# A change to a kernel

A Trainium2 kernel in raw Bass. Each change is traced through the code before it is run; then its result is given, and at the end why.

## The inputs

From the reference program:

~~~python
kernel_name = 'mk_gnn_resnorm_d1_gnn_r8_3a8f78'
_drawn_inputs = setup_inputs
def setup_inputs(seed: int=0):
    np.random.seed(seed)
    _w = jnp.asarray
    def _rec_inputs():
        import jax
        import jax.numpy as jnp
        _gk = jax.random.key(seed)
        x = -8.776e-05 + 1 * jax.random.normal(jax.random.fold_in(_gk, 1), (6250, 256), jnp.float32)
        _s = jax.random.randint(jax.random.fold_in(_gk, 2), (100000,), 0, 6250, jnp.int32)
        _d = jax.random.randint(jax.random.fold_in(_gk, 3), (100000,), 0, 6250, jnp.int32)
        _loop = jnp.arange(6250, dtype=jnp.int32)
        src = jnp.concatenate([_s, _d, _loop])
        dst = jnp.concatenate([_d, _s, _loop])
        _o = jnp.argsort(dst, stable=True)
        src = src[_o]
        dst = dst[_o]
        edge_type_16 = jax.random.randint(jax.random.fold_in(_gk, 12), (206250,), 0, 16, jnp.int32)
        edge_weight1 = jax.random.uniform(jax.random.fold_in(_gk, 13), (206250, 1), jnp.float32, 0.0, 0.999998)
        return (x, src, dst, edge_type_16, edge_weight1)
    x, src, dst, edge_type_16, edge_weight1 = _rec_inputs()
    def _L0_gnn_setup():
        import jax, jax.numpy as jnp
        import numpy as np
        N_NODES = 2500
        N_EDGES = 40000
        NUM_RELS = 16
        IN_FEAT = 256
        OUT_FEAT = 256
        key = jax.random.key(seed)
        k_h, k_w, k_n, k_s, k_d, k_r = jax.random.split(key, 6)
        h = jax.random.normal(k_h, (N_NODES, IN_FEAT), dtype=jnp.float32)
        weight = jax.random.normal(k_w, (NUM_RELS, IN_FEAT, OUT_FEAT), dtype=jnp.float32)
        norm = jax.random.uniform(k_n, (N_EDGES, 1), dtype=jnp.float32)
        src = jax.random.randint(k_s, (N_EDGES,), 0, N_NODES, dtype=jnp.int32)
        dst = jax.random.randint(k_d, (N_EDGES,), 0, N_NODES, dtype=jnp.int32)
        rel_type = jax.random.randint(k_r, (N_EDGES,), 0, NUM_RELS, dtype=jnp.int32)
        return {'h': h, 'weight': weight, 'norm': norm, 'src': src, 'dst': dst, 'rel_type': rel_type}
    _L0_gnn_all = _L0_gnn_setup()
    _L0_gnn_in = {k: v for k, v in _L0_gnn_all.items() if k in ('weight',)}
    del _L0_gnn_all
    return {'x': x, 'src': src, 'dst': dst, 'edge_type_16': edge_type_16, 'edge_weight1': edge_weight1, 'L0_gnn_weight': _L0_gnn_in['weight']}
def setup_inputs(seed=0):
    import zlib
    import numpy as np
    out = dict(_drawn_inputs(seed))
    spreads = {}
    factors = {}
    for name, (base, spread) in spreads.items():
        noise = np.random.default_rng([zlib.crc32(name.encode()), seed]).standard_normal(out[name].shape)
        drawn = base * np.exp(spread * noise) if base else spread * noise
        out[name] = jnp.asarray(drawn.astype(out[name].dtype))
    for name, factor in factors.items():
        out[name] = (out[name] * factor).astype(out[name].dtype)
    return out
~~~

## The kernel

This version passes the check below. Parts that the changes do not touch are left out, as marked.

~~~python
from contextlib import ExitStack
from math import ceil, sqrt
import concourse.bass as bass
from concourse import mybir
ALU = mybir.AluOpType
ACT = mybir.ActivationFunctionType
AX_X = mybir.AxisListType.X
F32 = mybir.dt.float32
F32R = mybir.dt.float32r
I32 = mybir.dt.int32
P = 128
EPS = 1e-5
SB = 128
UNIT = 4
SPREAD = 3.9
def windows(nodes, edges):
    degree = edges / nodes
    sigma = sqrt(degree)
    tiles = ceil((degree * SB + SPREAD * sigma * sqrt(SB)) / P)
    spans = []
    for b in range(0, SB, UNIT):
        first = degree * b - SPREAD * sigma * sqrt(b)
# ... lines 23 to 25 left out
    for t in range(tiles):
        units = [b for b, (first, last) in enumerate(spans) if first <= t <= last]
        found.append((UNIT * units[0], UNIT * (units[-1] + 1)))
    return found
def build(nc, x, src, dst, rel, norm, weight, out):
    N, F = x.shape
    E = src.shape[0]
    R = weight.shape[0]
    KH = F // P
    NB = ceil(N / SB)
    LAST = N - (NB - 1) * SB
    WIN = windows(N, E)
    CT = len(WIN)
    CE = CT * P
    WMAX = max(end - first for first, end in WIN) * R
    GN = 512 // R
    GROUPS = SB // GN
    OPEN = 2
    RING = 10
    BATCH = 7
    SROW = 330
    SROWS = E // SROW
    SP_ = 125
    SC = SROWS // SP_
    TAIL = 2 * CE
    PAD_DST = 1 << 19
    assert NB % 2 == 1 and 2 * CT % RING == 0 and CT % BATCH == 0 and GROUPS % OPEN == 0
    assert SROWS * SROW == E and SP_ * SC == SROWS and NB <= P and TAIL <= E
    group_tiles = []
    for g in range(GROUPS):
        hit = [t for t, (first, end) in enumerate(WIN) if first < (g + 1) * GN and end > g * GN]
        group_tiles.append((hit[0], hit[-1]))
    EVAC_LAG = 5
    PREPARE = (1, 2, 4, 6, 8, 12)
    PREPARE_0 = tuple(t + 19 for t in PREPARE)
    SEEK_ROW, SEEK_GATHER, SEEK_EDGE, SEEK_TURN, SEEK_TABLE = 2, 5, 10, 11, 13
    OPTIONAL = (CT - 2, CT - 1)
    CONFIRM = 3
    PRODUCT_FROM = 4
    NORM_AT = 10
    products_after = []
    done_products = 0
    for t in range(CT):
        upto = 0 if t < PRODUCT_FROM else ceil(KH * R * (t - PRODUCT_FROM + 1) / (CT - PRODUCT_FROM))
        products_after.append(upto - done_products)
        done_products = upto
    ET = 125
    NT = E // ET
    NR = 125
    NN = N // NR
    assert NT * ET == E and NN * NR == N and KH * P == F and ET <= P
    acc = nc.dram_tensor("acc", [N, F], F32, kind="Internal").ap()
    tail = nc.dram_tensor("tail", [4, TAIL + CE], I32, kind="Internal").ap()
    norm_i = norm.rearrange("e a -> (e a)").bitcast(I32)
    with ExitStack() as ctx:
        def sb(name, shape, dt=F32):
            return ctx.enter_context(nc.sbuf_tensor(name, shape, dt))
        def sem(name):
            return ctx.enter_context(nc.semaphore(name))
        w_sb = sb("w_sb", [P, R, KH, F])
        ident = sb("ident", [P, P])
        earlier = sb("earlier", [P, P])
        rel_iota = sb("rel_iota", [P, R])
        eps_col = sb("eps_col", [P, 1])
        ones = sb("ones", [P, 1])
        bound_row = sb("bound_row", [P, NB])
        bound_col = sb("bound_col", [P, 1])
        sample_i = sb("sample_i", [P, SC], I32)
        sample = sb("sample", [P, SC])
        below = sb("below", [P, SC, NB])
        hit_row = sb("hit_row", [P, 1])
# ... lines 97 to 105 left out
        rawf = sb("rawf", [CT, 3, P])
        meta = sb("meta", [P, 2, 4, CT])
        idx = sb("idx", [P, 2, CT], I32)
        key_a = sb("key_a", [P, CT])
        key = sb("key", [P, 2, CT])
        key_in = sb("key_in", [P, CT])
        key_hit = sb("key_hit", [P, CT])
        late_hits = sb("late_hits", [1, 2, len(OPTIONAL)], I32)
        hits = sb("hits", [P, 1])
        total = sb("total", [P, 1])
        win_base = sb("win_base", [P, CT])
        win_width = sb("win_width", [P, CT])
        block_base = sb("block_base", [P, NB + 1])
        col_iota = sb("col_iota", [P, WMAX])
        rows = sb("rows", [P, CT, F])
        hi = sb("hi", [P, RING, F], F32R)
        lo = sb("lo", [P, RING, F], F32R)
        onehot = sb("onehot", [P, RING, WMAX], F32R)
        a_sb = sb("a_sb", [P, 2, KH, R, SB])
        xr = sb("xr", [P, F])
        z = sb("z", [P, F])
        z_stat = sb("z_stat", [P, 6])
        z_mv = sb("z_mv", [P, 2])
        z_std = sb("z_std", [P, 1])
        z_rstd = sb("z_rstd", [P, 1])
        z_out = sb("z_out", [P, F])
        flag_f = sb("flag_f", [1, 1])
        flag_i = sb("flag_i", [1, 1], I32)
        g_src = sb("g_src", [P, 1], I32)
        g_dst = sb("g_dst", [P, 1], I32)
        g_rel = sb("g_rel", [P, 1], I32)
        g_norm = sb("g_norm", [P, 1])
        g_dstf = sb("g_dstf", [P, 1])
        g_relf = sb("g_relf", [P, 1])
        g_dstw = sb("g_dstw", [P, P])
        g_rows = sb("g_rows", [P, F])
        g_cur = sb("g_cur", [P, F])
        g_msg = sb("g_msg", [P, F])
        g_msgT = sb("g_msgT", [P, KH, P])
        g_mask = sb("g_mask", [P, R])
        g_y = sb("g_y", [P, F])
# ... lines 147 to 156 left out
        ps_a = ctx.enter_context(nc.psum_tensor("ps_a", [P, OPEN, KH, GN * R], F32))
        ps_m = ctx.enter_context(nc.psum_tensor("ps_m", [P, 512], F32))
        ps_f = ctx.enter_context(nc.psum_tensor("ps_f", [P, 512], F32))
        ps_z = ctx.enter_context(nc.psum_tensor("ps_z", [P, 2, 512], F32))
        ps_t = ps_m[:, 0:KH * P].rearrange("p (k e) -> p k e", k=KH)
        ps_d = ps_z[:, 1, 0:P]
        ps_r = ps_a[:, :, 0, :]
        ps_s = ps_z[:, 0, 0:F]
        s_w = sem("s_w")
        s_const = sem("s_const")
        s_acc = sem("s_acc")
# ... lines 168 to 204 left out
        s_hi = sem("s_hi")
        s_lo = sem("s_lo")
        s_tile = sem("s_tile")
        s_evac = sem("s_evac")
        s_prod = sem("s_prod")
        s_xr = sem("s_xr")
# ... lines 211 to 216 left out
        s_flag = sem("s_flag")
        s_total = sem("s_total")
        s_totalt = sem("s_totalt")
        s_go = sem("s_go")
        s_k = sem("s_k")
        s_base = sem("s_base")
        s_width = sem("s_width")
        s_ones = sem("s_ones")
        s_late = sem("s_late")
        s_late_hits = sem("s_late_hits")
        s_hitsum = sem("s_hitsum")
        s_rows = [sem(f"s_rows{t}") for t in range(CT)]
        block = ctx.enter_context(nc.Block())
        G = slice(0, ET)
        def at(b, per, more):
            u, k = b
            return k * per + more if u is None else u * (2 * per) + (k * per + more)
        def wait(eng, s, b, per, more):
            if b[0] is None and at(b, per, more) <= 0:
                return
            eng.wait_ge(s, at(b, per, more))
        def blocks(eng, one):
            one((None, 0), True, False, False)
            one((None, 1), True, True, False)
            one((None, 2), True, True, True)
            with eng.Fori(1, (NB - 1) // 2) as u:
                one((u, 1), True, True, True)
                one((u, 2), True, True, True)
            one((None, NB), False, True, True)
            one((None, NB + 1), False, False, True)
        def ring_slot(b, t):
            return (b[1] * CT + t) % RING
        def fast_sync(sp):
            def load_edges(b, first, arrays):
                if isinstance(b, int):
                    if b > 0:
                        sp.wait_ge(s_split, b)
                        sp.wait_ge(s_rawt, b)
                for a, v in enumerate(arrays):
                    sp.dma_start(raw[:, a, :], v[bass.ds(first, CE)].rearrange("(j p) -> j p", p=P)).then_inc(s_raw, 16)
            edges = (src, dst, rel, norm_i)
            tails = [tail[a, :] for a in range(4)]
            load_edges(0, 0, edges)
            sp.dma_start(sample_i[0:SP_, :], dst.rearrange("(p c e) -> p c e", c=SC, e=SROW)[:, :, 0],
                         allow_slow_non_contiguous=True).then_inc(s_sample, 16)
            sp.dma_start(xr[:, :], x[0:SB, :]).then_inc(s_xr, 16)
            sp.wait_ge(s_table, 1)
            load_edges(1, sp.value_load(first_i[0:1, 1:2], min_val=0, max_val=E - CE), edges)
            sp.dma_start(w_sb[:, :, :, :], weight.rearrange("r (k p) n -> p r k n", p=P)).then_inc(s_w, 16)
            for a, v in enumerate(edges):
                sp.dma_start(tail[a, 0:TAIL].rearrange("(p e) -> p e", p=64),
                             v[E - TAIL:E].rearrange("(p e) -> p e", p=64)).then_inc(s_tail, 16)
            sp.wait_ge(s_padset, 2)
            for a in range(4):
                sp.dma_start(tail[a, TAIL:TAIL + CE].rearrange("(p e) -> p e", p=64),
                             pad_i[:, int(a == 1), :]).then_inc(s_tail, 16)
            load_edges(2, sp.value_load(first_i[0:1, 2:3], min_val=0, max_val=E - CE), edges)
            with sp.Fori(1, NB - 3) as b:
                sp.wait_ge(s_split, b + 2)
                sp.wait_ge(s_rawt, b + 2)
                sp.sem_inc(s_tick, 1)
                load_edges(None, sp.value_load(first_i[0:1, bass.ds(b + 2, 1)], min_val=0, max_val=E - CE), edges)
                sp.wait_ge(s_z, b)
                sp.sem_inc(s_tick, 1)
                sp.dma_start(out[bass.ds(b * SB - SB, SB), :], z_out[:, :]).then_inc(s_out, 16)
                sp.dma_start(xr[:, :], x[bass.ds(b * SB, SB), :]).then_inc(s_xr, 16)
            for b in range(NB - 3, NB):
                if b == NB - 3:
                    sp.wait_ge(s_tail, 8 * 16)
                    load_edges(NB - 1, sp.value_load(first_i[0:1, NB - 1:NB], min_val=0, max_val=TAIL), tails)
                if b == NB - 2:
                    load_edges(NB, TAIL, tails)
                sp.wait_ge(s_z, b)
                rows_of = min(SB, N - b * SB)
                sp.dma_start(out[(b - 1) * SB:b * SB, :], z_out[:, :]).then_inc(s_out, 16)
                sp.dma_start(xr[0:rows_of, :], x[b * SB:b * SB + rows_of, :]).then_inc(s_xr, 16)
            sp.wait_ge(s_z, NB)
            sp.dma_start(out[(NB - 1) * SB:N, :], z_out[0:LAST, :]).then_inc(s_out, 16)
            sp.wait_ge(s_out, NB * 16)
        def fast_pool(pool):
            pool.memset(ident[:, :], 0.0).then_inc(s_const, 1)
            pool.iota(bound_row[:, :], [[SB, NB]], base=0, channel_multiplier=0,
                      allow_small_or_imprecise_dtypes=True).then_inc(s_const, 1)
            pool.iota(bound_col[:, :], [[0, 1]], base=0, channel_multiplier=SB,
                      allow_small_or_imprecise_dtypes=True).then_inc(s_const, 1)
            pool.wait_ge(s_const, 3)
            pool.affine_select(out=ident[:, :], in_=ident[:, :], compare_op=ALU.not_equal, fill=1.0,
                               base=0, pattern=[[-1, P]], channel_multiplier=1).then_inc(s_const, 1)
            pool.memset(pad_i[:, 0, :], 0).then_inc(s_padset, 1)
            pool.memset(pad_i[:, 1, :], PAD_DST).then_inc(s_padset, 1)
            pool.iota(block_base[:, :], [[SB * R, NB + 1]], base=0, channel_multiplier=0,
                      allow_small_or_imprecise_dtypes=True).then_inc(s_const, 1)
            pool.iota(col_iota[:, :], [[1, WMAX]], base=0, channel_multiplier=0,
                      allow_small_or_imprecise_dtypes=True).then_inc(s_const, 1)
            for width, t0, t1 in runs([(end - first) * R for first, end in WIN]):
                pool.memset(win_width[:, t0:t1], float(width)).then_inc(s_width, 1)
            gathered = [pool.alloc_register(f"gathered{t}") for t in OPTIONAL]
            last_row = pool.to_reg(N - 1)
            def gather(b, t):
                pool.indirect_dma_start(rows[:, t, :], None, x,
                                        bass.IndirectOffsetOnAxis(ap=idx[:, b[1] % 2, t:t + 1], axis=0),
                                        bounds_check=last_row, oob_is_err=False).then_inc(s_rows[t], 16)
            def confirm():
                for t, count in zip(OPTIONAL, gathered):
                    pool.wait_ge(s_rows[t], count)
                pool.sem_inc(s_late, 1)
            def gather_block(b, sums, products, rows_):
                if not sums:
                    return
                for t in range(CT):
                    if t == 0:
                        wait(pool, s_keys, b, 1, 1)
                    if t % BATCH == 0:
                        wait(pool, s_lo, b, 2 * CT, 2 * (t + BATCH - CT))
                        pool.sem_inc(s_tick, 1)
                    if t == CONFIRM and not (b[0] is None and b[1] == 0):
                        confirm()
                    if b[0] is None and b[1] == 0:
                        if t == SEEK_GATHER:
                            pool.wait_ge(s_hitrow, 1)
                            pool.indirect_dma_start(hit_dst[0:NB, :], None, dst.rearrange("(r e) -> r e", e=SROW),
                                                    bass.IndirectOffsetOnAxis(ap=hit_row_i[0:NB, :], axis=0),
                                                    bounds_check=SROWS - 1, oob_is_err=False).then_inc(s_hit, 16)
                        gather(b, t)
                        if t in OPTIONAL:
# ... lines 342 to 355 left out
        def fast_vector(dve):
            nf = [0]
            def done(ins):
                ins.then_inc(s_f, 1)
                nf[0] += 1
                dve.wait_ge(s_f, nf[0])
            def seek_samples():
                dve.wait_ge(s_sample, 16)
                done(dve.tensor_copy(sample[0:SP_, :], sample_i[0:SP_, :]))
                for c in range(SC):
                    dve.tensor_scalar(below[0:SP_, c, :], bound_row[0:SP_, :], sample[0:SP_, c:c + 1], None,
                                      ALU.is_gt).then_inc(s_seek, 1)
            B = slice(0, NB)
            def seek_row():
                dve.wait_ge(s_seekt, 1)
                done(dve.tensor_scalar(hit_row[B, :], ps_f[B, 0:1], -1.0, 0.0, ALU.add, ALU.max))
                dve.tensor_copy(hit_row_i[B, :], hit_row[B, :]).then_inc(s_hitrow, 1)
            def seek_edge():
                dve.wait_ge(s_hit, 16)
                done(dve.tensor_scalar(hit_cmp[B, :], hit_dst[B, :], bound_col[B, :], None, ALU.is_lt))
                done(dve.reduce_sum(hit_cnt[B, :], hit_cmp[B, :], axis=AX_X))
                dve.scalar_tensor_tensor(out=first_edge[B, :], in0=hit_row[B, :], scalar=float(SROW),
                                         in1=hit_cnt[B, :], op0=ALU.mult, op1=ALU.add).then_inc(s_first, 1)
            def seek_table():
                dve.wait_ge(s_firstt, 1)
                done(dve.tensor_scalar(first_row[0:1, 0:NB - 1], ps_f[0:1, 64:64 + NB - 1], float(E - CE), None,
                                       ALU.min))
                done(dve.tensor_scalar(first_row[0:1, NB - 1:NB], ps_f[0:1, 64 + NB - 1:64 + NB],
                                       float(-(E - TAIL)), 0.0, ALU.add, ALU.max))
                dve.tensor_copy(first_i[0:1, :], first_row[0:1, :]).then_inc(s_table, 1)
            def split_edges(b):
                wait(dve, s_raw, b, 64, 64)
                wait(dve, s_rawt, b, 1, 0)
                dve.tensor_copy(rawf[:, :, :], raw[:, 0:3, :]).then_inc(s_split, 1)
            def keys(b):
                k = b[1] % 2
                wait(dve, s_meta_f, b, 1, 1)
                m = meta[:, k, :, :]
                dve.tensor_copy(idx[:, k, :], m[:, 0, :]).then_inc(s_k, 1)
                dve.scalar_tensor_tensor(out=key_a[:, :], in0=m[:, 1, :], scalar=float(R), in1=m[:, 2, :],
# ... lines 396 to 398 left out
                dve.scalar_tensor_tensor(out=key[:, k, :], in0=key_a[:, :], scalar=base, in1=win_base[:, :],
                                         op0=ALU.subtract, op1=ALU.subtract).then_inc(s_k, 1)
                wait(dve, s_k, b, 6, 3)
                dve.sem_inc(s_keys, 1)
# ... lines 403 to 411 left out
            def convert_hits(b):
                wait(dve, s_hitsum, b, 1, 0)
                dve.tensor_copy(late_hits[0:1, b[1] % 2, :], ps_f[0:1, 300:300 + len(OPTIONAL)]).then_inc(s_late_hits, 1)
            def normalise(b):
                wait(dve, s_prod, b, 1, -1)
                wait(dve, s_xr, b, 16, -16)
                dve.tensor_tensor(z[:, :], xr[:, :], ps_z[:, b[1] % 2, 0:F], ALU.add).then_inc(s_zadd, 1)
                wait(dve, s_zadd, b, 1, -1)
                dve.bn_stats(z_stat[:, :], z[:, :]).then_inc(s_zvar, 1)
                wait(dve, s_zvar, b, 2, -3)
                dve.sem_inc(s_tick, 1)
                dve.bn_aggr(z_mv[:, :], z_stat[:, :]).then_inc(s_zvar, 1)
                wait(dve, s_zstd, b, 1, -1)
                dve.reciprocal(z_rstd[:, :], z_std[:, :]).then_inc(s_go, 1)
                wait(dve, s_go, b, 1, -1)
                wait(dve, s_out, b, 16, -32)
                dve.tensor_scalar(z_out[:, :], z[:, :], z_mv[:, 0:1], z_rstd[:, :],
                                  ALU.subtract, ALU.mult).then_inc(s_z, 1)
            def tile_block(b, sums, products, rows_):
                for t in range(CT):
                    if sums:
                        slot = ring_slot(b, t)
                        if t == prepare(b)[0]:
                            next_edges(split_edges, b)
                        if t == prepare(b)[3]:
                            next_edges(keys, b)
                        if t == prepare(b)[5]:
                            next_edges(convert_hits, b)
                        if not products and t in seek:
                            seek[t]()
                        first, end = WIN[t]
                        wait(dve, s_tile, b, CT, t + 1 - RING)
                        dve.tensor_scalar(onehot[:, slot, 0:(end - first) * R], col_iota[:, 0:(end - first) * R],
                                          key[:, b[1] % 2, t:t + 1], None, ALU.is_equal).then_inc(s_lo, 1)
                        wait(dve, s_hi, b, CT, t + 1)
                        dve.scalar_tensor_tensor(out=lo[:, slot, :], in0=rows[:, t, :], scalar=meta[:, b[1] % 2, 3, t:t + 1],
                                                 in1=hi[:, slot, :].bitcast(F32), op0=ALU.mult,
                                                 op1=ALU.subtract).then_inc(s_lo, 1)
                    if rows_ and t == NORM_AT:
                        normalise(b)
            for base, t0, t1 in runs([first * R for first, _ in WIN]):
                dve.memset(win_base[:, t0:t1], float(base)).then_inc(s_base, 1)
            dve.memset(total[:, :], 0.0).then_inc(s_base, 1)
            dve.memset(ones[:, :], 1.0).then_inc(s_ones, 1)
            dve.memset(eps_col[:, :], EPS).then_inc(s_ones, 1)
            split_edges((None, 0))
            dve.wait_ge(s_base, len(runs([first for first, _ in WIN])) + 1)
            dve.wait_ge(s_width, len(runs([end - first for first, end in WIN])))
            dve.wait_ge(s_const, 6)
            keys((None, 0))
# ... lines 462 to 471 left out
        def runs(values):
            starts = [n for n, v in enumerate(values) if n == 0 or v != values[n - 1]]
            return [(values[n], n, m) for n, m in zip(starts, starts[1:] + [len(values)])]
        def prepare(b):
            return PREPARE_0 if b[0] is None and b[1] == 0 else PREPARE
        def next_edges(step, b):
            step((b[0], b[1] + 1))
        def fast_scalar(act):
            def copy_edges(b):
                k = b[1] % 2
                wait(act, s_rawt, b, 1, 1)
                wait(act, s_lo, b, 2 * CT, -2 * CT)
                act.activation(meta[:, k, :, :], ps_m[:, 0:4 * CT].rearrange("p (a t) -> p a t", a=4),
                               ACT.Copy).then_inc(s_meta_f, 1)
            def evacuate(b, g):
                wait(act, s_tile, b, CT, group_tiles[g][1] + 1)
                if g == 0:
                    wait(act, s_prod, b, 1, -1)
                for h in range(KH):
                    act.activation(a_sb[:, b[1] % 2, h, :, g * GN:(g + 1) * GN],
                                   ps_a[:, g % OPEN, h, :].rearrange("p (n r) -> p r n", r=R),
                                   ACT.Copy).then_inc(s_evac, 1)
            def tile_block(b, sums, products, rows_):
                for t in range(CT):
                    if sums:
                        if t == prepare(b)[2]:
                            next_edges(copy_edges, b)
                        slot = ring_slot(b, t)
                        if t in OPTIONAL:
                            wait(act, s_late, b, 1, 1)
                        else:
                            wait(act, s_rows[t], b, 16, 16)
                        wait(act, s_tile, b, CT, t + 1 - RING)
                        if t == 0:
                            wait(act, s_meta_f, b, 1, 1)
                        act.activation(hi[:, slot, :], rows[:, t, :], ACT.Copy,
                                       scale=meta[:, b[1] % 2, 3, t:t + 1]).then_inc(s_hi, 1)
                    for g in range(GROUPS):
                        due = group_tiles[g][1] + EVAC_LAG
                        if sums and t == due:
                            evacuate(b, g)
                        if products and t == due - CT:
                            evacuate((b[0], b[1] - 1), g)
                    if rows_ and t == NORM_AT:
                        if b[0] is None and b[1] == 2:
                            act.wait_ge(s_ones, 2)
                        wait(act, s_zvar, b, 2, -2)
                        act.activation(z_std[:, :], z_mv[:, 1:2], ACT.Sqrt, bias=eps_col[:, :]).then_inc(s_zstd, 1)
            copy_edges((None, 0))
            blocks(act, tile_block)
        def fast_tensor(pe):
            def seek_count():
                pe.wait_ge(s_ones, 2)
                pe.wait_ge(s_seek, SC)
                for c in range(SC):
                    ins = pe.matmul(ps_f[0:NB, 0:1], below[0:SP_, c, :], ones[0:SP_, :], start=c == 0,
                                    stop=c == SC - 1)
                ins.then_inc(s_seekt, 1)
            def seek_turn():
                pe.wait_ge(s_first, 1)
                pe.transpose(ps_f[0:1, 64:64 + NB], first_edge[0:NB, :], ident[0:NB, 0:NB]).then_inc(s_firstt, 1)
            def sum_hits(b):
                wait(pe, s_k, b, 6, 5)
                wait(pe, s_late_hits, b, 1, -1)
                pe.matmul(ps_f[0:1, 300:300 + len(OPTIONAL)], ones[:, :], key_hit[:, OPTIONAL[0]:OPTIONAL[-1] + 1],
                          start=True, stop=True).then_inc(s_hitsum, 1)
            def turn_edges(b):
                wait(pe, s_split, b, 1, 1)
                wait(pe, s_meta_f, b, 1, 0)
                pe.sem_inc(s_tick, 1)
                for a in range(4):
                    v = rawf[:, a, :] if a < 3 else raw[:, a, :].bitcast(F32)
                    ins = pe.transpose(ps_m[:, a * CT:(a + 1) * CT], v, ident[0:CT, 0:CT])
                ins.then_inc(s_rawt, 1)
            def product(b, n):
                r, h = n // KH, n % KH
                if n == 0:
                    if b[0] is None and b[1] == 1:
                        pe.wait_ge(s_w, 16)
                    wait(pe, s_evac, b, GROUPS * KH, 0)
                    wait(pe, s_zadd, b, 1, -2)
                ins = pe.matmul(ps_z[:, (b[1] + 1) % 2, 0:F], a_sb[:, (b[1] + 1) % 2, h, r, :], w_sb[:, r, h, :],
                                start=n == 0, stop=n == KH * R - 1)
                if n == KH * R - 1:
                    ins.then_inc(s_prod, 1)
            def tile_block(b, sums, products, rows_):
                n = 0
                for t in range(CT):
                    if sums:
                        slot = ring_slot(b, t)
                        if t == prepare(b)[1]:
                            next_edges(turn_edges, b)
                        if t == prepare(b)[4]:
                            next_edges(sum_hits, b)
                        if t == SEEK_TURN and not products:
                            seek_turn()
                        wait(pe, s_lo, b, 2 * CT, 2 * t + 2)
                        first, end = WIN[t]
                        groups = [g for g in range(GROUPS) if first < (g + 1) * GN and end > g * GN]
                        for g in groups:
                            if group_tiles[g][0] == t:
                                wait(pe, s_evac, b, GROUPS * KH, KH * (g + 1 - OPEN))
                        for h in range(KH):
                            for part in (hi, lo):
                                for g in groups:
                                    begin, stop = max(first, g * GN), min(end, (g + 1) * GN)
                                    opens = group_tiles[g][0] == t and part is hi
                                    ins = pe.matmul(
                                        ps_a[:, g % OPEN, h, (begin - g * GN) * R:(stop - g * GN) * R],
                                        part[:, slot, h * P:(h + 1) * P],
                                        onehot[:, slot, (begin - first) * R:(stop - first) * R],
                                        start=opens, stop=False, skip_group_check=True)
                        ins.then_inc(s_tile, 1)
                    if products:
                        for _ in range(products_after[t]):
                            product(b, n)
                            n += 1
            pe.wait_ge(s_const, 4)
            turn_edges((None, 0))
            seek_count()
            blocks(pe, tile_block)
            pe.wait_ge(s_totalt, 1)
            pe.matmul(ps_f[0:1, 256:257], total[:, :], ones[:, :], start=True, stop=True).then_inc(s_flag, 1)
        def uncounted(eng):
            eng.wait_ge(s_flag, 3)
            return eng.value_load(flag_i[0:1, 0:1], min_val=0, max_val=1)
        def general_sync(sp):
            sp.dma_start(acc, x).then_inc(s_acc, 16)
            sp.wait_ge(s_start, 1)
            sp.wait_ge(s_acc, 16)
            with sp.Fori(0, NT) as i:
                sp.wait_ge(s_free, i + 1)
                sp.sem_inc(s_tick, 1)
                at = bass.ds(i * ET, ET)
                sp.dma_start(g_src[G, :], src[at].rearrange("(p a) -> p a", a=1)).then_inc(s_meta, 16)
                sp.dma_start(g_dst[G, :], dst[at].rearrange("(p a) -> p a", a=1)).then_inc(s_meta, 16)
                sp.dma_start(g_rel[G, :], rel[at].rearrange("(p a) -> p a", a=1)).then_inc(s_meta, 16)
                sp.dma_start(g_norm[G, :], norm[at, :]).then_inc(s_meta, 16)
            sp.wait_ge(s_free, NT + 1)
            with sp.Fori(0, NN) as t:
                sp.dma_start(g_rows[0:NR, :], acc[bass.ds(t * NR, NR), :]).then_inc(s_nin, 16)
                sp.wait_ge(s_nout, t + 1)
                sp.sem_inc(s_tick, 1)
                sp.dma_start(out[bass.ds(t * NR, NR), :], n_out[0:NR, :]).then_inc(s_nst, 16)
                sp.wait_ge(s_nst, t * 16 + 16)
                sp.sem_inc(s_tick, 1)
        def general_pool(pool):
# ... lines 619 to 628 left out
            with pool.Fori(0, NT) as i:
                pool.wait_ge(s_meta, i * 64 + 64)
                pool.sem_inc(s_tick, 1)
                pool.indirect_dma_start(g_rows[G, :], None, x, bass.IndirectOffsetOnAxis(ap=g_src[G, :], axis=0),
                                        bounds_check=last_row, oob_is_err=False).then_inc(s_row, 16)
                pool.indirect_dma_start(g_cur[G, :], None, acc, bass.IndirectOffsetOnAxis(ap=g_dst[G, :], axis=0),
                                        bounds_check=last_row, oob_is_err=False).then_inc(s_cur, 16)
                pool.wait_ge(s_upd, i + 1)
                pool.sem_inc(s_tick, 1)
                pool.indirect_dma_start(acc, bass.IndirectOffsetOnAxis(ap=g_toi[G, :], axis=0), g_cur[G, :], None,
                                        bounds_check=last_row, oob_is_err=False).then_inc(s_store, 16)
                pool.wait_ge(s_store, i * 16 + 16)
                pool.sem_inc(s_free, 1)
        def general_vector(dve):
            dve.wait_ge(s_const, 9)
            with dve.Fori(0, NT) as i:
                n = 0
                c = i * 11
                def done(ins):
                    ins.then_inc(s_v, 1)
                dve.wait_ge(s_meta, i * 64 + 64)
                done(dve.tensor_copy(g_dstf[G, :], g_dst[G, :]))
# ... lines 651 to 681 left out
            L = slice(0, NR)
            with dve.Fori(0, NN) as t:
# ... lines 684 to 694 left out
                dve.tensor_scalar(n_out[L, :], g_rows[L, :], n_mv[L, 0:1], n_rstd[L, :],
                                  ALU.subtract, ALU.mult).then_inc(s_v, 1)
                dve.wait_ge(s_v, c + 4)
                dve.sem_inc(s_nout, 1)
        def general_scalar(act):
            with act.Fori(0, NT) as i:
                act.wait_ge(s_tp, i * 3 + 2)
                act.activation(g_msgT[:, :, 0:ET], ps_t[:, :, 0:ET], ACT.Copy).then_inc(s_tc, 1)
            with act.Fori(0, NN) as t:
                act.wait_ge(s_nvar, t + 1)
                act.activation(n_std[0:NR, :], n_mv[0:NR, 1:2], ACT.Sqrt, bias=eps_col[0:NR, :]).then_inc(s_nstd, 1)
        def general_tensor(pe):
            with pe.Fori(0, NT) as i:
                pe.wait_ge(s_v, i * 11 + 5)
                for k in range(KH):
                    pe.transpose(ps_t[:, k, 0:ET], g_msg[G, k * P:(k + 1) * P], ident[G, 0:ET]).then_inc(s_tp, 1)
                pe.transpose(ps_d[G, 0:ET], g_dstw[G, 0:ET], ident[G, 0:ET]).then_inc(s_tp, 1)
                pe.wait_ge(s_tc, i + 1)
                for r in range(R):
                    if r >= 2:
                        pe.wait_ge(s_relu, i * R + r - 1)
                    for k in range(KH):
                        ins = pe.matmul(ps_r[G, r % 2, 0:F], g_msgT[:, k, 0:ET], w_sb[:, r, k, :],
                                        start=k == 0, stop=k == KH - 1)
                    ins.then_inc(s_rel, 1)
                pe.wait_ge(s_relu, i * R + R)
                pe.matmul(ps_s[G, :], g_eq[G, 0:ET], g_y[G, :], start=True, stop=True).then_inc(s_sum, 1)
        @block.sync
        def _(sp):
            fast_sync(sp)
            with sp.If(uncounted(sp) == 1):
                general_sync(sp)
        @block.gpsimd
        def _(pool):
            fast_pool(pool)
            with pool.If(uncounted(pool) == 1):
                general_pool(pool)
        @block.vector
        def _(dve):
            fast_vector(dve)
            with dve.If(uncounted(dve) == 1):
                general_vector(dve)
        @block.scalar
        def _(act):
            fast_scalar(act)
            with act.If(uncounted(act) == 1):
                general_scalar(act)
        @block.tensor
        def _(pe):
            fast_tensor(pe)
            with pe.If(uncounted(pe) == 1):
                general_tensor(pe)
_INS = ["x", "src", "dst", "edge_type_16", "edge_weight1", "L0_gnn_weight"]
def kernel(**inputs):
# ... lines 749 to 753 left out
    for name in _INS:
        a = np.ascontiguousarray(inputs[name])
        arrays[f"in_{name}"] = a
        args.append(nc.dram_tensor(f"in_{name}", a.shape, mybir.dt.from_np(a.dtype), kind="ExternalInput").ap())
    out = nc.dram_tensor("out", inputs["x"].shape, F32, kind="ExternalOutput").ap()
    build(nc, *args, out)
    return run_bass_kernel_spmd(nc, [arrays], core_ids=[0]).results[0]["out"]
~~~

## The check

Each version is built for the chip and then run in the instruction-level simulator with its race detector on. The run must end, and the outputs must be finite and agree with the reference within bounds. A version can fail by a data race, a semaphore race, a deadlock, NaN or inf, wrong values, a read of memory that it has not written, or a refusal by the build. The simulator fills memory that was never written with NaN and refuses most reads of bytes that still belong to an earlier tile. The race detector takes semaphore waits and drains, with what follows from them, as order. Queue order serves between TensorE's matmuls and transposes, except in the row-tile case below; on another engine it does not order a compute instruction's write after an earlier compute instruction's read, whatever the distance. It also counts as data races, when nothing orders them, two engines on one PSUM bank and 32-partition quadrant, reads included; two matmuls from different row tiles of one tiling mode into one bank and quadrant; and two Pool instructions in which different Q7 cores both read or both write the same 16 partitions, the cores being counted from each operand's start partition. A wait on an engine's compute instruction covers its earlier compute instructions. Most reads of SBUF or PSUM bytes last written under another tensor's name are refused, padding included.

## Change 1, to the kernel above

~~~diff
--- before.py
+++ after.py
@@ -42,6 +42,7 @@
     GROUPS = SB // GN
     OPEN = 2
     RING = 10
+    ROWS = 14
     BATCH = 7
     SROW = 330
     SROWS = E // SROW
@@ -49,7 +50,7 @@
     SC = SROWS // SP_
     TAIL = 2 * CE
     PAD_DST = 1 << 19
-    assert NB % 2 == 1 and 2 * CT % RING == 0 and CT % BATCH == 0 and GROUPS % OPEN == 0
+    assert NB % 2 == 1 and 2 * CT % RING == 0 and 2 * CT % ROWS == 0 and ROWS >= 2 * BATCH and CT % BATCH == 0 and GROUPS % OPEN == 0
     assert SROWS * SROW == E and SP_ * SC == SROWS and NB <= P and TAIL <= E
     group_tiles = []
     for g in range(GROUPS):
@@ -59,6 +60,8 @@
     PREPARE = (1, 2, 4, 6, 8, 12)
     PREPARE_0 = tuple(t + 19 for t in PREPARE)
     SEEK_ROW, SEEK_GATHER, SEEK_EDGE, SEEK_TURN, SEEK_TABLE = 2, 5, 10, 11, 13
+    WEIGHTS_AT = {2 * n + 1: n for n in range(R)}
+    WEIGHTS_BEFORE = 6
     OPTIONAL = (CT - 2, CT - 1)
     CONFIRM = 3
     PRODUCT_FROM = 4
@@ -80,9 +83,11 @@
     with ExitStack() as ctx:
         def sb(name, shape, dt=F32):
             return ctx.enter_context(nc.sbuf_tensor(name, shape, dt))
+        fast = ExitStack()
+        def sbf(name, shape, dt=F32):
+            return fast.enter_context(nc.sbuf_tensor(name, shape, dt))
         def sem(name):
             return ctx.enter_context(nc.semaphore(name))
-        w_sb = sb("w_sb", [P, R, KH, F])
         ident = sb("ident", [P, P])
         earlier = sb("earlier", [P, P])
         rel_iota = sb("rel_iota", [P, R])
@@ -117,11 +122,10 @@
         win_width = sb("win_width", [P, CT])
         block_base = sb("block_base", [P, NB + 1])
         col_iota = sb("col_iota", [P, WMAX])
-        rows = sb("rows", [P, CT, F])
+        rows = sb("rows", [P, ROWS, F])
         hi = sb("hi", [P, RING, F], F32R)
         lo = sb("lo", [P, RING, F], F32R)
         onehot = sb("onehot", [P, RING, WMAX], F32R)
-        a_sb = sb("a_sb", [P, 2, KH, R, SB])
         xr = sb("xr", [P, F])
         z = sb("z", [P, F])
         z_stat = sb("z_stat", [P, 6])
@@ -129,6 +133,13 @@
         z_std = sb("z_std", [P, 1])
         z_rstd = sb("z_rstd", [P, 1])
         z_out = sb("z_out", [P, F])
+        w_raw = sb("w_raw", [P, 2, KH, F])
+        w_hi = sbf("w_hi", [P, R, KH, F], F32R)
+        w_lo = sbf("w_lo", [P, R, KH, F], F32R)
+        a_hi = sbf("a_hi", [P, 2, KH, R, SB], F32R)
+        a_lo = sbf("a_lo", [P, 2, KH, R, SB], F32R)
+        fast.close()
+        w_sb = sb("w_sb", [P, R, KH, F])
         flag_f = sb("flag_f", [1, 1])
         flag_i = sb("flag_i", [1, 1], I32)
         g_src = sb("g_src", [P, 1], I32)
@@ -225,7 +236,11 @@
         s_late = sem("s_late")
         s_late_hits = sem("s_late_hits")
         s_hitsum = sem("s_hitsum")
+        s_whi = sem("s_whi")
+        s_wlo = sem("s_wlo")
+        s_alo = sem("s_alo")
         s_rows = [sem(f"s_rows{t}") for t in range(CT)]
+        s_wraw = [sem(f"s_wraw{n}") for n in range(2)]
         block = ctx.enter_context(nc.Block())
         G = slice(0, ET)
         def at(b, per, more):
@@ -244,6 +259,8 @@
                 one((u, 2), True, True, True)
             one((None, NB), False, True, True)
             one((None, NB + 1), False, False, True)
+        def rows_slot(b, t):
+            return (b[1] * CT + t) % ROWS
         def ring_slot(b, t):
             return (b[1] * CT + t) % RING
         def fast_sync(sp):
@@ -260,9 +277,14 @@
             sp.dma_start(sample_i[0:SP_, :], dst.rearrange("(p c e) -> p c e", c=SC, e=SROW)[:, :, 0],
                          allow_slow_non_contiguous=True).then_inc(s_sample, 16)
             sp.dma_start(xr[:, :], x[0:SB, :]).then_inc(s_xr, 16)
+            def load_weights(n):
+                if n >= 2:
+                    sp.wait_ge(s_wlo, n - 1)
+                sp.dma_start(w_raw[:, n % 2, :, :], weight[n, :, :].rearrange("(k p) n -> p k n", p=P))                    .then_inc(s_wraw[n % 2], 16)
+            for n in range(WEIGHTS_BEFORE):
+                load_weights(n)
             sp.wait_ge(s_table, 1)
             load_edges(1, sp.value_load(first_i[0:1, 1:2], min_val=0, max_val=E - CE), edges)
-            sp.dma_start(w_sb[:, :, :, :], weight.rearrange("r (k p) n -> p r k n", p=P)).then_inc(s_w, 16)
             for a, v in enumerate(edges):
                 sp.dma_start(tail[a, 0:TAIL].rearrange("(p e) -> p e", p=64),
                              v[E - TAIL:E].rearrange("(p e) -> p e", p=64)).then_inc(s_tail, 16)
@@ -270,6 +292,8 @@
             for a in range(4):
                 sp.dma_start(tail[a, TAIL:TAIL + CE].rearrange("(p e) -> p e", p=64),
                              pad_i[:, int(a == 1), :]).then_inc(s_tail, 16)
+            for n in range(WEIGHTS_BEFORE, R):
+                load_weights(n)
             load_edges(2, sp.value_load(first_i[0:1, 2:3], min_val=0, max_val=E - CE), edges)
             with sp.Fori(1, NB - 3) as b:
                 sp.wait_ge(s_split, b + 2)
@@ -313,7 +337,7 @@
             gathered = [pool.alloc_register(f"gathered{t}") for t in OPTIONAL]
             last_row = pool.to_reg(N - 1)
             def gather(b, t):
-                pool.indirect_dma_start(rows[:, t, :], None, x,
+                pool.indirect_dma_start(rows[:, rows_slot(b, t), :], None, x,
                                         bass.IndirectOffsetOnAxis(ap=idx[:, b[1] % 2, t:t + 1], axis=0),
                                         bounds_check=last_row, oob_is_err=False).then_inc(s_rows[t], 16)
             def confirm():
@@ -327,7 +351,7 @@
                     if t == 0:
                         wait(pool, s_keys, b, 1, 1)
                     if t % BATCH == 0:
-                        wait(pool, s_lo, b, 2 * CT, 2 * (t + BATCH - CT))
+                        wait(pool, s_lo, b, 2 * CT, 2 * (t + BATCH - ROWS))
                         pool.sem_inc(s_tick, 1)
                     if t == CONFIRM and not (b[0] is None and b[1] == 0):
                         confirm()
@@ -427,10 +451,22 @@
                 wait(dve, s_out, b, 16, -32)
                 dve.tensor_scalar(z_out[:, :], z[:, :], z_mv[:, 0:1], z_rstd[:, :],
                                   ALU.subtract, ALU.mult).then_inc(s_z, 1)
+            def lower_part(b, g):
+                for h in range(KH):
+                    wait(dve, s_evac, b, GROUPS * KH, KH * g + h + 1)
+                    at_g = slice(g * GN, (g + 1) * GN)
+                    dve.tensor_tensor(a_lo[:, b[1] % 2, h, :, at_g],
+                                      ps_a[:, g % OPEN, h, :].rearrange("p (n r) -> p r n", r=R),
+                                      a_hi[:, b[1] % 2, h, :, at_g].bitcast(F32), ALU.subtract).then_inc(s_alo, 1)
             def tile_block(b, sums, products, rows_):
                 for t in range(CT):
                     if sums:
                         slot = ring_slot(b, t)
+                        if not products and t in WEIGHTS_AT:
+                            n = WEIGHTS_AT[t]
+                            dve.wait_ge(s_whi, n + 1)
+                            dve.tensor_tensor(w_lo[:, n, :, :], w_raw[:, n % 2, :, :],
+                                              w_hi[:, n, :, :].bitcast(F32), ALU.subtract).then_inc(s_wlo, 1)
                         if t == prepare(b)[0]:
                             next_edges(split_edges, b)
                         if t == prepare(b)[3]:
@@ -444,9 +480,15 @@
                         dve.tensor_scalar(onehot[:, slot, 0:(end - first) * R], col_iota[:, 0:(end - first) * R],
                                           key[:, b[1] % 2, t:t + 1], None, ALU.is_equal).then_inc(s_lo, 1)
                         wait(dve, s_hi, b, CT, t + 1)
-                        dve.scalar_tensor_tensor(out=lo[:, slot, :], in0=rows[:, t, :], scalar=meta[:, b[1] % 2, 3, t:t + 1],
+                        dve.scalar_tensor_tensor(out=lo[:, slot, :], in0=rows[:, rows_slot(b, t), :], scalar=meta[:, b[1] % 2, 3, t:t + 1],
                                                  in1=hi[:, slot, :].bitcast(F32), op0=ALU.mult,
                                                  op1=ALU.subtract).then_inc(s_lo, 1)
+                    for g in range(GROUPS):
+                        due = group_tiles[g][1] + EVAC_LAG + 1
+                        if sums and t == due:
+                            lower_part(b, g)
+                        if products and t == due - CT:
+                            lower_part((b[0], b[1] - 1), g)
                     if rows_ and t == NORM_AT:
                         normalise(b)
             for base, t0, t1 in runs([first * R for first, _ in WIN]):
@@ -488,12 +530,16 @@
                 if g == 0:
                     wait(act, s_prod, b, 1, -1)
                 for h in range(KH):
-                    act.activation(a_sb[:, b[1] % 2, h, :, g * GN:(g + 1) * GN],
+                    act.activation(a_hi[:, b[1] % 2, h, :, g * GN:(g + 1) * GN],
                                    ps_a[:, g % OPEN, h, :].rearrange("p (n r) -> p r n", r=R),
                                    ACT.Copy).then_inc(s_evac, 1)
             def tile_block(b, sums, products, rows_):
                 for t in range(CT):
                     if sums:
+                        if not products and t in WEIGHTS_AT:
+                            n = WEIGHTS_AT[t]
+                            act.wait_ge(s_wraw[n % 2], 16 * (n // 2 + 1))
+                            act.activation(w_hi[:, n, :, :], w_raw[:, n % 2, :, :], ACT.Copy).then_inc(s_whi, 1)
                         if t == prepare(b)[2]:
                             next_edges(copy_edges, b)
                         slot = ring_slot(b, t)
@@ -504,7 +550,7 @@
                         wait(act, s_tile, b, CT, t + 1 - RING)
                         if t == 0:
                             wait(act, s_meta_f, b, 1, 1)
-                        act.activation(hi[:, slot, :], rows[:, t, :], ACT.Copy,
+                        act.activation(hi[:, slot, :], rows[:, rows_slot(b, t), :], ACT.Copy,
                                        scale=meta[:, b[1] % 2, 3, t:t + 1]).then_inc(s_hi, 1)
                     for g in range(GROUPS):
                         due = group_tiles[g][1] + EVAC_LAG
@@ -547,11 +593,14 @@
                 r, h = n // KH, n % KH
                 if n == 0:
                     if b[0] is None and b[1] == 1:
-                        pe.wait_ge(s_w, 16)
-                    wait(pe, s_evac, b, GROUPS * KH, 0)
+                        pe.wait_ge(s_wlo, R)
+                    wait(pe, s_alo, b, GROUPS * KH, 0)
                     wait(pe, s_zadd, b, 1, -2)
-                ins = pe.matmul(ps_z[:, (b[1] + 1) % 2, 0:F], a_sb[:, (b[1] + 1) % 2, h, r, :], w_sb[:, r, h, :],
-                                start=n == 0, stop=n == KH * R - 1)
+                terms = ((a_hi, w_hi), (a_hi, w_lo), (a_lo, w_hi))
+                for m, (a_part, w_part) in enumerate(terms):
+                    ins = pe.matmul(ps_z[:, (b[1] + 1) % 2, 0:F], a_part[:, (b[1] + 1) % 2, h, r, :],
+                                    w_part[:, r, h, :], start=n == 0 and m == 0,
+                                    stop=n == KH * R - 1 and m == len(terms) - 1)
                 if n == KH * R - 1:
                     ins.then_inc(s_prod, 1)
             def tile_block(b, sums, products, rows_):
@@ -570,7 +619,7 @@
                         groups = [g for g in range(GROUPS) if first < (g + 1) * GN and end > g * GN]
                         for g in groups:
                             if group_tiles[g][0] == t:
-                                wait(pe, s_evac, b, GROUPS * KH, KH * (g + 1 - OPEN))
+                                wait(pe, s_alo, b, GROUPS * KH, KH * (g + 1 - OPEN))
                         for h in range(KH):
                             for part in (hi, lo):
                                 for g in groups:
@@ -597,6 +646,7 @@
             return eng.value_load(flag_i[0:1, 0:1], min_val=0, max_val=1)
         def general_sync(sp):
             sp.dma_start(acc, x).then_inc(s_acc, 16)
+            sp.dma_start(w_sb[:, :, :, :], weight.rearrange("r (k p) n -> p r k n", p=P)).then_inc(s_w, 16)
             sp.wait_ge(s_start, 1)
             sp.wait_ge(s_acc, 16)
             with sp.Fori(0, NT) as i:
@@ -704,6 +754,7 @@
                 act.wait_ge(s_nvar, t + 1)
                 act.activation(n_std[0:NR, :], n_mv[0:NR, 1:2], ACT.Sqrt, bias=eps_col[0:NR, :]).then_inc(s_nstd, 1)
         def general_tensor(pe):
+            pe.wait_ge(s_w, 16)
             with pe.Fori(0, NT) as i:
                 pe.wait_ge(s_v, i * 11 + 5)
                 for k in range(KH):
~~~

### Trace

1. Hunks in order.
 - `ROWS = 14`, with new asserts.
 - `WEIGHTS_AT = {2 * n + 1: n ...}` and `WEIGHTS_BEFORE = 6`.
 - `w_sb` leaves the top of the allocations. A second stack `fast` appears with `sbf`.
 - `rows` shrinks from CT to ROWS slots and `a_sb` goes away.
 - `w_raw` (2 slots), `w_hi`, `w_lo`, `a_hi` and `a_lo` appear. `fast.close()` follows, then `w_sb` at the freed place.
 - Semaphores `s_whi`, `s_wlo`, `s_alo` and `s_wraw[2]`; helper `rows_slot`.
 - Sync: `load_weights(n)` for 0..5 before `s_table`, and for 6..15 after the tail copies.
 - Pool: gather slot, and the batch wait becomes `t + BATCH - ROWS`.
 - Vector: `lower_part`, the `w_lo` subtraction, the `rows` slot.
 - Scalar: `a_hi`, the `w_hi` copy, the `rows` slot.
 - Tensor: three-term product; waits move from `s_evac`/`s_w` to `s_alo`/`s_wlo`.
 - General path: loads `w_sb` itself; tensor waits `s_w`.

2. Constants. N=6250, E=206250, R=16, F=256, so KH=2 and NB=49. The degree is 33 and sigma 5.745, so tiles = ceil((4224+253.5)/128) = 35 = CT. 2*CT = 70, 70 % 14 = 0, 14 >= 2*7, 35 % 7 = 0. All asserts hold. GN=32, GROUPS=4.

3. Space. Do the four new 32 KiB tensors fit? 4 * 32768 + 4096 for `w_raw` = 135168 bytes. `rows` is 14336, `hi` and `lo` 20480, `onehot` 12800 (WMAX 320, windows of at most 20 nodes). The remaining printed small tensors come to roughly 16 KB. The sum is near 199 KB against about 212992 usable, with the few unseen names small. `w_sb`, the flags and the `g_*` tensors lie over the closed stack's 128 KiB. No refusal follows from this.

4. Rows ring. At batch t the pool waits for `2 * (t + 7 - 14)`, that is, tiles up to t-8 finished. The batch writes tiles t..t+6, and the last one replaces tile t-8. At t=14 the count is 14, covering tiles 0..6; tiles 14..20 replace 0..6. In block 1, t=0, the slots are 35 % 14 = 7 up to 13, previously tiles 21..27; the wait is 70-14 = 56, which covers tiles 0..27. The scalar read of a slot precedes the vector read through `s_hi`, so `s_lo` covers both readers. Correct.

5. Does `confirm()` now come too late? Tiles 33 and 34 of block b need `s_late`, incremented by the pool at t=3 of block b+1. Before that the pool needs tiles up to 27 of block b, and the next block's keys (t=4, or t=23 in block 0). Neither depends on tile 33. That ring does not lock.

6. Group tiles. Group 0 ends at tile 9, group 1 at 17, group 2 at 26, group 3 at 34, with starts near 0, 7, 15 and 23. Evacuations fall at t = 14, 22, 31, 39; `lower_part` at 15, 23, 32, 40.
 - Group 2 opens at t=15 needing `s_alo` >= 2. The vector engine does this at its own t=15, after `lo` of tile 15, and that needs `s_tile` 6, `s_hi` 16 and `s_evac` 2, among others; `s_evac` in turn needs `s_tile` 10.
 - Group 3 at t=23 needs 4, given at vector t=23.
 - The product at t=4 of the next block needs 8 per block; the last `lower_part` runs at t=5 there, waiting on nothing from the product.
 No cycle here.

7. PSUM banks. Each (g, h) of `ps_a` is 512 fp32, one 2 KiB bank. The vector engine waits `KH * g + h + 1` on `s_evac` before reading the bank the scalar engine just read, so the two reads of one bank are ordered. The tensor engine reopens it only after `s_alo`. Only one PSUM input is used in that `tensor_tensor`; the Trainium skill, in "PSUM — Partial Sum Buffer", allows at most one.

8. Weight staging, block 0 only (`not products`). Slots alternate n % 2. `load_weights(n)` waits `s_wlo` >= n-1, so weight n-2 has been read by the vector engine and, before it, by the scalar engine. Each slot has its own semaphore: weight n waits 16*(n//2+1). First trips: t=1, n=0, `s_wraw[0]` >= 16; t=3, n=1, `s_wraw[1]` >= 16; t=11, n=5, `s_wraw[1]` >= 48. Loads 0..5 are issued before `sp.wait_ge(s_table, 1)`; load 5 needs `s_wlo` 4, met at t=7. All good up to t=12.

9. What happens at t=13? WEIGHTS_AT[13] = 6. The scalar engine executes `act.wait_ge(s_wraw[n % 2], 16 * (n // 2 + 1))`, that is, `s_wraw[0]` >= 64. Loads 0, 2 and 4 give 48. The fourth increment is `load_weights(6)`, which sits in `for n in range(WEIGHTS_BEFORE, R)`, after `sp.wait_ge(s_table, 1)` on the same sync queue.

10. Who increments `s_table`? Only `seek_table` in the printed code: `dve.tensor_copy(first_i[0:1, :], first_row[0:1, :]).then_inc(s_table, 1)`. It is called through `if not products and t in seek: seek[t]()`, with `SEEK_TABLE` = 13. The dictionary `seek` is in left-out lines; the constant, and the predecessors at 10 and 11 (`SEEK_EDGE`, `SEEK_TURN`), place it at 13.

11. Which comes first on the vector engine at t=13? The new weight lines stand directly after `slot = ring_slot(b, t)`, above the prepare steps and above the `seek` test. So the engine first executes `dve.wait_ge(s_whi, n + 1)` with n=6, `s_whi` >= 7. Six increments exist, from n=0..5. The seventh is the scalar copy of step 9.

12. The cycle: vector waits for `s_whi` 7; scalar waits for `s_wraw[0]` 64; sync waits for `s_table` 1 before issuing load 6; `s_table` comes from the vector instruction behind its own wait. The Trainium skill, in "PSUM — Partial Sum Buffer", calls the vector and scalar queues strict FIFO, so nothing behind the wait can pass it. No other engine increments any of the three in the printed lines. Tensor and pool then run dry too.

13. Remaining places. F32R operands of the product match the kind already used by `hi`, `lo` and `onehot`. The flags lie over the freed region and are due after the tensor engine's last flag matmul, behind all products; the exact lines are left out. The general path's `w_sb` load matters only if the flag is 1. Before t=13 nothing printed races or reads unwritten bytes: `w_hi` and `w_lo` are written before use.

14. Forecast. The asserts and space should let the kernel build, and tiles 0..12 of block 0 should run. At tile 13 the vector engine should stop for weight 6 before it produces the table that sync needs in order to load weight 6. This holds on every schedule, so a deadlock is expected first. The residual doubt is the unseen `seek` dictionary.

Verdict before the run: it deadlocks (chance of passing: 4 in 100).

### Result

The version deadlocked.

~~~text
DeadlockException: Deadlock detected!
simulate(): machine quiescent with 34 timeline(s) still parked — deadlock:
  core 0 I-2310: parked on SemWait { wait: SyncWait { sync_type: semaphore, id: 201, ant_name: Some("s_wraw0"), wait_mode: sem_ge_imm, wait_value: Some(64), wait_reg: None }, receive_overhead_ns: 8 }
  core 0 I-3217: parked on SemWait { wait: SyncWait { sync_type: semaphore, id: 141, ant_name: Some("s_lo"), wait_mode: sem_ge_imm, wait_value: Some(28), wait_reg: None }, receive_overhead_ns: 29 }
  core 0 I-343: parked on SemWait { wait: SyncWait { sync_type: semaphore, id: 141, ant_name: Some("s_lo"), wait_mode: sem_ge_imm, wait_value: Some(28), wait_reg: None }, receive_overhead_ns: 8 }
[cut]
~~~

## Trying a fix

Steps 9 to 12 found it. `I-2310` is the wait on `s_wraw0` for 64, weight 6's copy; loads 0, 2 and 4 give 48. The two `s_lo` waits for 28 need tile 13. `WEIGHTS_BEFORE = 6` leaves load 6 behind `s_table`; a repair must issue it earlier.

~~~diff
--- before.py
+++ after.py
@@ -62,5 +62,5 @@
     SEEK_ROW, SEEK_GATHER, SEEK_EDGE, SEEK_TURN, SEEK_TABLE = 2, 5, 10, 11, 13
     WEIGHTS_AT = {2 * n + 1: n for n in range(R)}
-    WEIGHTS_BEFORE = 6
+    WEIGHTS_BEFORE = 7
     OPTIONAL = (CT - 2, CT - 1)
     CONFIRM = 3
~~~

Load 6 needs `s_wlo` 5, given at t=9, so it precedes the table wait without a new cycle. `seek_table` at t=13 then frees sync; load 7 needs only `s_wlo` 6 from t=11, and load 15 needs 14 from t=27. The edge loads keep their order, and the first is issued before its use at t=20. Space is unchanged. The remaining risk is a hidden fault in the later rings or in the left-out flag lines. Chance of passing: 86 in 100.

The patched version passed the check.

The run confirms that the circle is gone and that no second fault shows in the simulator (the patched version was not run on a chip). The patch cures it and gives up no part of the change. "must issue it earlier" is too strong: moving the `seek` test above the weight lines should also break the circle, untested. "needs only `s_wlo` 6" omits the earlier sync waits, `s_table` and `s_padset` among them. `seek_table` at t=13 rests on left-out lines.

## Why change 1 failed

The deciding rule is the one used in step 12: an in-order instruction stream cannot pass its own wait. Before the change the weights came in one DMA into their own `w_sb`, and no tile of block 0 waited for them; the first wait was the product's, in block 1. The Trainium skill's page "Debugging Trainium Hangs" names unsatisfiable semaphore waits as a cause of hangs, so a chip would hang too (not run).

The trace in hindsight. The forecast was right. Steps 9 to 12 decided it, and the message confirms the wait of step 9. Step 8 says "load 5 needs `s_wlo` 4, met at t=7", which is right, since weight 3 is subtracted at tile 7. Step 4 says "that is, tiles up to t-8 finished" for a count of 2 * (t - 7), which also holds. Step 5 is false in one place: it puts the next block's keys at "t=4, or t=23 in block 0", but `keys` runs at `prepare(b)[3]`, which is 6, or 25 in block 0; 4 and 23 are `prepare(b)[2]`, the tiles of `copy_edges`. Its conclusion stands, since tile 25 still comes before tiles 33 and 34. Step 10 rested on the left-out `seek` dictionary, and step 3's total on unseen buffers and rough sums; the run reached simulation, which settles that the build accepted the space. Step 13's order of the flag tensors over the freed region rested on left-out lines; the patched version passed the check.

To carry over. When loads are staged through a small ring and split around a wait on the issuing queue, check that every load whose use must come before the instruction that satisfies that wait is issued ahead of the wait. Within one step, the order of the waits decides which loads those are.
